# A change to a kernel

A Trainium2 kernel in Tile for eight cores. Each change is traced through the code before it is run; then its result is given, and at the end why.

## The inputs

From the reference program:

~~~python
kernel_name = 'mk_vit_tower_d1_tok_img1024_r4_e381e9'
~~~

The reference program's inputs, by name, type and shape, before any split over the cores:

~~~text
x: bfloat16 [64, 3, 96, 96]
L0_tok_W: bfloat16 [256, 768]
L0_tok_b: bfloat16 [256]
L0_tok_cls_token: bfloat16 [1, 1, 256]
L0_tok_pos_embedding: bfloat16 [1, 37, 256]
L0_attn_Wq: bfloat16 [256, 1024]
L0_attn_bq: bfloat16 [1024]
L0_attn_Wk: bfloat16 [256, 1024]
L0_attn_bk: bfloat16 [1024]
L0_attn_Wv: bfloat16 [256, 1024]
L0_attn_bv: bfloat16 [1024]
L0_attn_Wo: bfloat16 [1024, 256]
L0_attn_bo: bfloat16 [256]
L0_ffn_q_node_w: bfloat16 [15, 256]
L0_ffn_q_node_b: bfloat16 [15]
L0_ffn_q_w1: bfloat16 [16, 256, 64]
L0_ffn_q_b1: bfloat16 [16, 64]
L0_ffn_q_w2: bfloat16 [16, 64, 256]
L0_ffn_q_b2: bfloat16 [16, 256]
L0_ffn_k_node_w: bfloat16 [15, 256]
L0_ffn_k_node_b: bfloat16 [15]
L0_ffn_k_w1: bfloat16 [16, 256, 64]
L0_ffn_k_b1: bfloat16 [16, 64]
L0_ffn_k_w2: bfloat16 [16, 64, 256]
L0_ffn_k_b2: bfloat16 [16, 256]
L0_ffn_v_node_w: bfloat16 [15, 256]
L0_ffn_v_node_b: bfloat16 [15]
L0_ffn_v_w1: bfloat16 [16, 256, 64]
L0_ffn_v_b1: bfloat16 [16, 64]
L0_ffn_v_w2: bfloat16 [16, 64, 256]
L0_ffn_v_b2: bfloat16 [16, 256]
~~~

## The kernel

This version passes the check below.

~~~python
import concourse.bass as bass
import concourse.tile as tile
from concourse import mybir
from concourse.masks import make_identity
from concourse.kernels.custom_comms.mesh import tile_mesh_allgather_device
BF = mybir.dt.bfloat16
F32 = mybir.dt.float32
I32 = mybir.dt.int32
AF = mybir.ActivationFunctionType
OP = mybir.AluOpType
AX = mybir.AxisListType
CORES = ("core_a", "core_b", "hbm")
FFN = ("q", "k", "v")
EPS = 1e-5
MAGIC, K1, K2 = float(0x5F1FFFF9), 2.38924456, 0.703952253
def input_shard_spec():
    return {"x": (CORES, None, None, None)}
def kernel(tc, ins, outs):
    nc = tc.nc
    out = outs[0][:]
    ins = {k: v[:] for k, v in ins.items()}
    vec, act, pe, pool, sp = nc.vector, nc.scalar, nc.tensor, nc.gpsimd, nc.sync
    p = "L0_tok_", "L0_attn_", "L0_ffn_"
    W, Wb, cls, pos = (ins[p[0] + n] for n in ("W", "b", "cls_token", "pos_embedding"))
    A = {n: ins[p[1] + n] for n in ("Wq", "bq", "Wk", "bk", "Wv", "bv", "Wo", "bo")}
    Fi = {f: {n: ins[f"{p[2]}{f}_{n}"] for n in ("node_w", "node_b", "w1", "b1", "w2", "b2")} for f in FFN}
    with tc.sbuf_pool(name="const", bufs=1) as cp, tc.sbuf_pool(name="work", bufs=2) as wp, \
            tc.psum_pool(name="ps", bufs=8) as pp:
        def psum(shape, dt, name):
            return pp.tile(shape, dt, name=name, tag="ps")
        xs = [cp.tile([72, 1536], BF, name=f"xs{h}") for h in range(2)]
        Ws = cp.tile([128, 2, 768], BF, name="Ws")
        rows = cp.tile([18, 128], BF, name="rows")
        posr = cp.tile([128, 256], BF, name="posr")
        bb = cp.tile([128, 256], BF, name="bb")
        zx = cp.tile([128, 512], BF, name="zx")
        ident = cp.tile([128, 128], BF, name="ident")
        vec.memset(zx[:], 0.0)
        pool.memset(posr[:], 0.0)
        pool.memset(bb[:], 0.0)
        make_identity(nc, ident[:])
        for h in range(2):
            sp.dma_start(out=xs[h][:], in_=ins["x"][4 * h:4 * h + 4].rearrange("b c (hp ph) w -> (b c hp) (ph w)", ph=16))
        sp.dma_start(out=Ws[:], in_=W.rearrange("(t p) k -> p t k", p=128))
        dummy = cp.tile([128, 1], F32, name="dummy")
        vec.memset(dummy[:], 1.0)
        dummy2 = cp.tile([128, 1], F32, name="dummy2")
        act.activation(dummy2[:], dummy[:], AF.Exp)
        for i in range(2):
            act.dma_start(out=bb[64 * i + 1:64 * i + 37, :], in_=Wb.partition_broadcast(36))
            act.dma_start(out=bb[64 * i:64 * i + 1, :], in_=cls[0])
            sp.dma_start(out=posr[64 * i:64 * i + 37, :], in_=pos[0])
        ident32 = cp.tile([128, 128], F32, name="ident32")
        vec.tensor_copy(ident32[:], ident[:])
        ones = cp.tile([128, 32], F32, name="ones")
        vec.memset(ones[:], 1.0 / 256.0)
        bc = cp.tile([128, 128], F32, name="bc")
        vec.memset(bc[:], 0.5 * K2 / 32.0)
        gm = cp.tile([128, 4], F32, name="gm")
        vec.memset(gm[:], 0.0)
        for k in range(4):
            vec.memset(gm[32 * k:32 * k + 32, k:k + 1], 1.0)
        H = range(2)
        xT = [cp.tile([128, 2, 3, 4, 64], BF, name=f"xT{h}") for h in H]
        xhi = [cp.tile([128, 2, 8, 64], BF, name=f"xhi{l}") for l in range(2)]
        xlo = [cp.tile([128, 2, 8, 64], BF, name=f"xlo{l}") for l in range(2)]
        k32 = cp.tile([128, 8, 323], F32, name="k32")
        h2 = cp.tile([128, 2, 8, 64], F32, name="h2")
        hidv = [cp.tile([128, 8, 4, 64], BF, name=f"hidv{h}") for h in H]
        q2 = [cp.tile([128, 2, 175], BF, name=f"q2_{h}") for h in H]
        P = [cp.tile([128, 2, 128], BF, name=f"P{h}") for h in H]
        for h in H:
            vec.memset(xT[h][:], 0.0)
        def rowload(q, a, b, src):
            q.dma_start(out=rows[a:b, :], in_=src.rearrange("(t p) -> t p", p=128))
        Wt = {n: cp.tile([128, 2, 1024], BF, name=n) for n in ("Wq", "Wk", "Wv")}
        sp.dma_start(out=Wt["Wv"][:], in_=A["Wv"].rearrange("(c p) n -> p c n", p=128))
        bvb = cp.tile([128, 1024], BF, name="bvb")
        sp.dma_start(out=bvb[:], in_=A["bv"].partition_broadcast(128))
        for n in ("Wq", "Wk"):
            sp.dma_start(out=Wt[n][:], in_=A[n].rearrange("(c p) n -> p c n", p=128))
        posb = cp.tile([128, 256], F32, name="posb")
        pbh = cp.tile([128, 256], BF, name="pbh")
        pbl = cp.tile([128, 256], BF, name="pbl")
        pool.tensor_tensor(posb[:], posr[:], bb[:], OP.add)
        pool.tensor_copy(pbh[:], posb[:])
        pool.tensor_tensor(pbl[:], posb[:], pbh[:], OP.subtract)
        rowload(pool, 0, 8, A["bq"])
        rowload(pool, 8, 16, A["bk"])
        rowload(pool, 16, 18, A["bo"])
        pool.memset(k32[:, :, 296:323], 0.0)
        nws = cp.tile([45, 256], BF, name="nws")
        nbb = cp.tile([128, 45], BF, name="nbb")
        b1s = cp.tile([128, 3, 8], BF, name="b1s")
        b2x = cp.tile([128, 3, 256], BF, name="b2x")
        for i, f in enumerate(FFN):
            pool.dma_start(out=nws[15 * i:15 * i + 15, :], in_=Fi[f]["node_w"])
            pool.dma_start(out=nbb[:, 15 * i:15 * i + 15], in_=Fi[f]["node_b"].partition_broadcast(128))
        pool.memset(b2x[:], 0.0)
        for t in xhi[1:] + xlo[1:]:
            for c in range(2):
                pool.memset(t[:, c, :, 37:64], 0.0)
        for c in range(2):
            pool.memset(h2[:, c, :, 37:64], 0.0)
        for i, f in enumerate(FFN):
            pool.dma_start(out=b1s[:, i, :], in_=Fi[f]["b1"].rearrange("l h -> (l h)").rearrange("(p j) -> p j", j=8))
            pool.dma_start(out=b2x[0:128:8, i, :], in_=Fi[f]["b2"])
        for h in H:
            pool.memset(q2[h][:, :, 148:175], 0.0)
            pool.memset(P[h][:], 0.0)
            for j in range(8):
                pool.memset(hidv[h][:, j, :, 37:64], 0.0)
        Wo = cp.tile([128, 8, 256], BF, name="Wo")
        sp.dma_start(out=Wo[:], in_=A["Wo"].rearrange("(t p) n -> p t n", p=128))
        w1, w2 = {}, {}
        for f in FFN:
            w1[f] = cp.tile([128, 2, 1024], BF, name=f"w1{f}")
            for c in range(2):
                sp.dma_start(out=w1[f][:, c, :].rearrange("p (l h) -> p l h", l=16),
                             in_=Fi[f]["w1"][:, c * 128:(c + 1) * 128, :].rearrange("l p h -> p l h"))
            w2[f] = cp.tile([128, 8, 256], BF, name=f"w2{f}")
            sp.dma_start(out=w2[f][:], in_=Fi[f]["w2"].rearrange("l h o -> (l h) o").rearrange("(p j) o -> p j o", j=8))
        WT = cp.tile([128, 6, 256], BF, name="WT")
        rT = cp.tile([128, 18], F32, name="rT")
        hh = cp.tile([128, 2, 8, 37], F32, name="hh")
        def warm(n):
            d = psum([128, 512], F32, "warm")
            for _ in range(n):
                pe.matmul(d[:], lhsT=zx[:, 0:128], rhs=zx[:], start=True, stop=True)
        xp = [cp.tile([72, 2, 6, 8, 16], BF, name=f"xp{h}") for h in H]
        def relay(h):
            xv = xs[h][:].rearrange("p (ph w) -> p ph w", w=96)
            for hf in range(2):
                vec.tensor_copy(xp[h][:, hf], xv[:, hf * 8:(hf + 1) * 8, :].rearrange("p a (w b) -> p w a b", w=6))
        def xtrans(h):
            pt = psum([128, 2, 6, 72], BF, "pt")
            for hf in range(2):
                for w in range(6):
                    pe.transpose(pt[:, hf, w, :].rearrange("p (c b q) -> p b c q", c=3, b=4), xp[h][:, hf, w].rearrange("p a b -> p (a b)"), ident[0:72, 0:72])
            for hf in range(2):
                dst = xT[h][:, hf].rearrange("p c b n -> p (c b) n")[:, :, 1:37].rearrange("p x (q w) -> p x q w", w=6)
                (vec.tensor_copy, act.copy)[hf](dst, pt[:, hf].rearrange("p w (x q) -> p x q w", q=6))
        def wtrans():
            for t in range(2):
                wps = psum([128, 6, 128], BF, "wps")
                for k in range(6):
                    pe.transpose(wps[:, k, :], Ws[:, t, k * 128:(k + 1) * 128], ident[:])
                (act.copy, vec.tensor_copy)[t](WT[:, :, t * 128:(t + 1) * 128], wps[:])
        def embed(pr):
            h, q = divmod(pr, 2)
            ps = psum([128, 256], F32, "eps")
            for k in range(6):
                c, hf = divmod(k, 2)
                pe.matmul(ps[:], lhsT=xT[h][:, hf, c, 2 * q:2 * q + 2, :].rearrange("p b n -> p (b n)"), rhs=WT[:, k, :], start=k == 0, stop=False)
            pe.matmul(ps[:], lhsT=ident[:], rhs=pbh[:], start=False, stop=False)
            pe.matmul(ps[:], lhsT=ident[:], rhs=pbl[:], start=False, stop=True)
            return ps
        def ln1(h, es):
            st = wp.tile([128, 2, 6], F32, name="bst")
            mv = wp.tile([128, 2, 2], F32, name="mv")
            for q in range(2):
                vec.bn_stats(st[:, q], es[q][:])
                vec.bn_aggr(mv[:, q], st[:, q])
            v, y, t1, r = (wp.tile([128, 2], F32, name=f"l{n}") for n in "vytr")
            vec.tensor_scalar(v[:], mv[:, :, 1], EPS, None, OP.add)
            vec.tensor_scalar(y[:].bitcast(I32), v[:].bitcast(I32), -0.5, MAGIC, OP.mult, OP.add)
            vec.tensor_tensor(t1[:], y[:], y[:], OP.mult)
            vec.tensor_tensor(t1[:], t1[:], v[:], OP.mult)
            vec.scalar_tensor_tensor(y[:], t1[:], K1, y[:], OP.subtract, OP.mult)
            vec.scalar_tensor_tensor(t1[:], y[:], K2 * K2, y[:], OP.mult, OP.mult)
            vec.tensor_tensor(t1[:], t1[:], v[:], OP.mult)
            vec.tensor_scalar(y[:], y[:], 0.5 * K2, None, OP.mult)
            vec.scalar_tensor_tensor(r[:], t1[:], 3.0, y[:], OP.subtract, OP.mult)
            for q in range(2):
                xh = wp.tile([128, 256], F32, name="xh")
                vec.tensor_scalar(xh[:], es[q][:], mv[:, q, 0:1], r[:, q:q + 1], OP.subtract, OP.mult)
                tp = psum([128, 2, 128], F32, "xtp")
                for c in range(2):
                    pe.transpose(tp[:, c], xh[:, c * 128:(c + 1) * 128], ident32[:])
                d = slice(4 * h + 2 * q, 4 * h + 2 * q + 2)
                tv = tp[:].rearrange("p c (i n) -> p c i n", i=2)
                act.copy(xhi[0][:, :, d, :], tv)
                vec.tensor_tensor(xlo[0][:, :, d, :], tv, xhi[0][:, :, d, :], OP.subtract)
        hs = [wp.tile([128, 256], F32, name=f"hs{pr}", bufs=1) for pr in range(4)]
        def htrans(pr):
            tp = psum([128, 2, 128], F32, "htp")
            for c in range(2):
                pe.transpose(tp[:, c], hs[pr][:, c * 128:(c + 1) * 128], ident32[:])
            for c in range(2):
                act.activation(hh[:, c, 2 * pr:2 * pr + 2, :], tp[:, c].rearrange("p (i n) -> p i n", i=2)[:, :, 0:37], AF.Identity, bias=rT[:, 16 + c:17 + c])
        def smalls():
            rps = psum([128, 18], BF, "rps")
            pe.transpose(rps[:], rows[:], ident[0:18, 0:18])
            vec.tensor_copy(rT[:], rps[:])
        def ln_stats(src, g, l):
            n = 37 * g
            sq = wp.tile([128, 2, 4 * g, 37], F32, name=f"sq{g}", bufs=1)
            for t in range(2):
                act.activation(sq[:, t], src(t, 0, 4 * g), AF.Square)
            st = psum([128, 2, g, 37], F32, "st")
            for s in range(2):
                for t in range(2):
                    for k in range(4):
                        rhs = sq[:, t, k * g:(k + 1) * g] if s else src(t, k * g, (k + 1) * g)
                        pe.matmul(st[32 * k:32 * k + 32, s], lhsT=ones[:], rhs=rhs, start=t == 0, stop=t == 1, tile_position=(0, 32 * k))
            st = st[:].rearrange("p s g n -> p s (g n)")
            def tile_(name):
                return wp.tile([128, n], F32, name=f"{name}{g}")
            m, m2, v, y, t1 = tile_("m"), tile_("m2"), tile_("v"), tile_("y"), tile_("t1")
            vec.tensor_copy(m[:], st[:, 0])
            vec.tensor_tensor(m2[:], m[:], m[:], OP.mult)
            vec.scalar_tensor_tensor(v[:], st[:, 1], EPS, m2[:], OP.add, OP.subtract)
            vec.tensor_scalar(y[:].bitcast(I32), v[:].bitcast(I32), -0.5, MAGIC, OP.mult, OP.add)
            vec.tensor_tensor(t1[:], y[:], y[:], OP.mult)
            vec.tensor_tensor(t1[:], t1[:], v[:], OP.mult)
            vec.scalar_tensor_tensor(y[:], t1[:], K1, y[:], OP.subtract, OP.mult)
            vec.scalar_tensor_tensor(t1[:], y[:], K2 * K2, y[:], OP.mult, OP.mult)
            vec.tensor_tensor(t1[:], t1[:], v[:], OP.mult)
            yb = wp.tile([128, 4, n], F32, name=f"yb{g}")
            vec.tensor_tensor(yb[:], y[:].unsqueeze(1).to_broadcast([128, 4, n]), gm[:].unsqueeze(2).to_broadcast([128, 4, n]), OP.mult)
            R = wp.tile([128, 2, 4, n], F32, name=f"R{g}")
            vec.scalar_tensor_tensor(R[:, 0], t1[:].unsqueeze(1).to_broadcast([128, 4, n]), 3.0, yb[:], OP.subtract, OP.mult)
            vec.scalar_tensor_tensor(R[:, 1], m[:].unsqueeze(1).to_broadcast([128, 4, n]), -1.0, R[:, 0], OP.mult, OP.mult)
            return R
        def ln_apply(src, R, g, l, i0):
            bps = [psum([128, 4 * g, 37], F32, f"bps{s}") for s in range(2)]
            for s in range(2):
                pe.matmul(bps[s][:], lhsT=bc[:], rhs=R[:, s], start=True, stop=True)
            xa = wp.tile([128, 2, 4 * g, 37], F32, name=f"xa{g}", bufs=1)
            for t in range(2):
                vec.tensor_tensor(xa[:, t], src(t, 0, 4 * g), bps[0][:], OP.mult)
                vec.tensor_tensor(xa[:, t], xa[:, t], bps[1][:], OP.add)
                d = slice(i0, i0 + 4 * g)
                act.copy(xhi[l][:, t, d, 0:37], xa[:, t])
                vec.tensor_tensor(xlo[l][:, t, d, 0:37], xa[:, t], xhi[l][:, t, d, 0:37], OP.subtract)
        q32 = cp.tile([128, 8, 8, 37], F32, name="q32")
        def qk():
            for t in range(8):
                for nm in ("Wq", "Wk"):
                    ps = psum([128, 8, 37], F32, "qps")
                    n = 0
                    for c in range(2):
                        for xx in (xhi, xlo):
                            pe.matmul(ps[:], lhsT=Wt[nm][:, c, t * 128:(t + 1) * 128], rhs=xx[0][:, c, :, 0:37], start=n == 0, stop=n == 3)
                            n += 1
                    if nm == "Wq":
                        act.activation(q32[:, t], ps[:], AF.Identity, bias=rT[:, t:t + 1])
                    else:
                        vec.tensor_scalar(k32[:, t, 0:296], ps[:].rearrange("p i n -> p (i n)"), rT[:, 8 + t:9 + t], None, OP.add)
        v32 = [cp.tile([128, 1024], F32, name=f"v32_{pr}") for pr in range(4)]
        def vproj(pr):
            for g in range(2):
                ps = psum([128, 512], F32, "vps2")
                n = 0
                for c in range(2):
                    for xx in (xhi, xlo):
                        lt = xx[0][:, c, 2 * pr:2 * pr + 2, :].rearrange("p i n -> p (i n)")
                        pe.matmul(ps[:], lhsT=lt, rhs=Wt["Wv"][:, c, g * 512:(g + 1) * 512], start=n == 0, stop=n == 3)
                        n += 1
                vec.tensor_tensor(v32[pr][:, g * 512:(g + 1) * 512], ps[:], bvb[:, g * 512:(g + 1) * 512], OP.add)
        def scores(pr):
            ps = [psum([128, 8, 37], F32, f"sps{e}") for e in range(2)]
            for t in range(8):
                for i in range(2):
                    a = (2 * pr + i) * 37
                    for e in range(2):
                        r = slice(64 * e, 64 * e + 64)
                        pe.matmul(ps[e][64 * i:64 * i + 64, t, :], lhsT=k32[r, t, a:a + 64], rhs=q32[r, t, 2 * pr + i, :], start=True, stop=True)
            res = []
            for e in range(2):
                s = wp.tile([128, 8, 37], F32, name=f"s32_{e}")
                act.activation(s[:], ps[e][:], AF.Copy, scale=0.125)
                res.append(s)
            return res
        ohi = [cp.tile([128, 8, 4, 37], BF, name=f"ohi{h}") for h in H]
        olo = [cp.tile([128, 8, 4, 37], BF, name=f"olo{h}") for h in H]
        def attnv(pr, s32):
            ps = [psum([128, 8, 37], F32, f"ops{i}") for i in range(2)]
            for t in range(8):
                for i in range(2):
                    for e in range(2):
                        r = slice(64 * i, 64 * i + 37)
                        c0 = (2 * t + e) * 64
                        pe.matmul(ps[i][64 * e:64 * e + 64, t, :], lhsT=v32[pr][r, c0:c0 + 64], rhs=s32[e][r, t, :], start=True, stop=True)
            h, q = divmod(pr, 2)
            for i in range(2):
                act.copy(ohi[h][:, :, 2 * q + i, :], ps[i][:])
                vec.tensor_tensor(olo[h][:, :, 2 * q + i, :], ps[i][:], ohi[h][:, :, 2 * q + i, :], OP.subtract)
        def wo(h):
            for c in range(2):
                ps = psum([128, 4, 37], F32, "wops")
                n = 0
                for t in range(8):
                    for o in (ohi, olo):
                        pe.matmul(ps[:], lhsT=Wo[:, t, c * 128:(c + 1) * 128], rhs=o[h][:, t], start=n == 0, stop=n == 15)
                        n += 1
                vec.tensor_tensor(h2[:, c, 4 * h:4 * h + 4, 0:37], ps[:], hh[:, c, 4 * h:4 * h + 4], OP.add)
        nwT = cp.tile([128, 2, 45], BF, name="nwT")
        nnb = cp.tile([128, 45], F32, name="nnb")
        b1c = cp.tile([128, 3, 8], F32, name="b1c")
        def node_setup():
            nps = psum([128, 2, 46], BF, "nps")
            for c in range(2):
                pe.transpose(nps[:, c, 0:45], nws[:, c * 128:(c + 1) * 128], ident[0:45, 0:45])
            vec.tensor_copy(nwT[:], nps[:, :, 0:45])
            pool.tensor_scalar(nnb[:], nbb[:], -1.0, None, OP.mult)
            pool.tensor_copy(b1c[:], b1s[:])
        def bits(h):
            sps = psum([128, 2, 45], F32, "sp")
            for q in range(2):
                n = 0
                for c in range(2):
                    for xx in (xhi, xlo):
                        a = 4 * h + 2 * q
                        lt = xx[1][:, c, a:a + 2, :].rearrange("p i n -> p (i n)")
                        pe.matmul(sps[:, q, :], lhsT=lt, rhs=nwT[:, c, :], start=n == 0, stop=n == 3)
                        n += 1
            b = wp.tile([128, 6, 15], BF, name="bits")
            vec.tensor_tensor(b[:].rearrange("p (r f) n -> p r (f n)", f=3), sps[:], nnb[:].unsqueeze(1).to_broadcast([128, 2, 45]), OP.is_ge)
            prev = wp.tile([128, 6, 2], BF, name="t1")
            vec.tensor_copy(prev[:, :, 1], b[:, :, 0])
            vec.tensor_scalar(prev[:, :, 0], b[:, :, 0], -1.0, 1.0, OP.mult, OP.add)
            for lv in (1, 2):
                n = 2 ** lv
                cur = wp.tile([128, 6, n, 2], BF, name=f"t{lv + 1}")
                vec.tensor_tensor(cur[:, :, :, 1], prev[:], b[:, :, n - 1:2 * n - 1], OP.mult)
                vec.tensor_tensor(cur[:, :, :, 0], prev[:], cur[:, :, :, 1], OP.subtract)
                prev = cur[:].rearrange("p g n t -> p g (n t)")
            sr = wp.tile([128, 6, 8, 2, 8], BF, name="sr")
            pb = prev.unsqueeze(3).to_broadcast([128, 6, 8, 8])
            vec.tensor_tensor(sr[:, :, :, 1, :], pb, b[:, :, 7:15].unsqueeze(3).to_broadcast([128, 6, 8, 8]), OP.mult)
            vec.tensor_tensor(sr[:, :, :, 0, :], pb, sr[:, :, :, 1, :], OP.subtract)
            return sr
        M = [cp.tile([128, 3, 4, 64], BF, name=f"M{h}") for h in H]
        def mask(h, sr):
            for q in range(2):
                mp = psum([128, 3, 128], BF, "mp")
                for f in range(3):
                    pe.transpose(mp[:, f, :], sr[:, 3 * q + f].rearrange("p a b c -> p (a b c)"), ident[:])
                act.copy(M[h][:, :, 2 * q:2 * q + 2, :].rearrange("p f i n -> p f (i n)"), mp[:])
        k2 = [cp.tile([128, 2, 4, 37], BF, name=f"k2_{h}") for h in H]
        v2 = [cp.tile([128, 256], BF, name=f"v2_{pr}") for pr in range(4)]
        def up(h, i):
            f = FFN[i]
            if f == "v":
                hid = hidv[h][:, :, :, 0:37]
            else:
                hid = wp.tile([128, 8, 4, 37], BF, name="hid")[:]
            rl = wp.tile([128, 8, 4, 37], BF, name="rl")
            w1v = w1[f][:].rearrange("p c (q j) -> p c q j", j=8)
            for j in range(8):
                ps = psum([128, 4, 37], F32, "hps")
                for c in range(2):
                    pe.matmul(ps[:], lhsT=w1v[:, c, :, j], rhs=xhi[1][:, c, 4 * h:4 * h + 4, 0:37], start=c == 0, stop=c == 1)
                if j % 4 == 2:
                    vec.tensor_scalar(rl[:, j], ps[:], b1c[:, i, j:j + 1], 0.0, OP.add, OP.max)
                else:
                    act.activation(rl[:, j], ps[:], AF.Relu, bias=b1c[:, i, j:j + 1])
            return hid, rl
        def domask(h, i, hr):
            hid, rl = hr
            for j in range(8):
                vec.tensor_tensor(hid[:, j], rl[:, j], M[h][:, i, :, 0:37], OP.mult)
        def down(h, i, hr):
            f = FFN[i]
            hid = hr[0]
            if f != "v":
                for c in range(2):
                    ps = psum([128, 4, 37], F32, "ups")
                    pe.matmul(ps[:], lhsT=b2x[:, i, c * 128:(c + 1) * 128], rhs=M[h][:, i, :, 0:37], start=True, stop=False)
                    for j in range(8):
                        pe.matmul(ps[:], lhsT=w2[f][:, j, c * 128:(c + 1) * 128], rhs=hid[:, j], start=False, stop=j == 7)
                    act.copy(q2[h][:, c, 0:148] if f == "q" else k2[h][:, c].rearrange("p i n -> p (i n)"), ps[:].rearrange("p i n -> p (i n)"))
            else:
                for q in range(2):
                    s2 = slice(2 * q, 2 * q + 2)
                    ps = psum([128, 256], F32, "u2ps")
                    pe.matmul(ps[:], lhsT=M[h][:, i, s2, :].rearrange("p i n -> p (i n)"), rhs=b2x[:, i, :], start=True, stop=False)
                    for j in range(8):
                        pe.matmul(ps[:], lhsT=hidv[h][:, j, s2, :].rearrange("p i n -> p (i n)"), rhs=w2[f][:, j, :], start=False, stop=j == 7)
                    (act.copy if q == 0 else vec.tensor_copy)(v2[2 * h + q][:], ps[:])
        ht = [cp.tile([128, 2, 256], F32, name=f"ht{h}") for h in H]
        def h2trans(h):
            for q in range(2):
                a = 4 * h + 2 * q
                tp = psum([128, 256], F32, "tp")
                for c in range(2):
                    pe.transpose(tp[:, c * 128:(c + 1) * 128], h2[:, c, a:a + 2, :].rearrange("p i n -> p (i n)"), ident32[:])
                act.copy(ht[h][:, q], tp[:])
        def softmax(h):
            ps = psum([128, 2, 37], F32, "s2ps")
            for q in range(2):
                for i in range(2):
                    a = (2 * q + i) * 37
                    for c in range(2):
                        pe.matmul(ps[64 * i:64 * i + 64, q, :], lhsT=q2[h][:, c, a:a + 64], rhs=k2[h][:, c, 2 * q + i, :], start=c == 0, stop=c == 1)
            mx = wp.tile([128, 2], F32, name="mx")
            vec.tensor_reduce(mx[:], ps[:], AX.X, OP.max)
            sh = wp.tile([128, 2, 37], F32, name="sh")
            vec.tensor_tensor(sh[:], ps[:], mx[:].unsqueeze(2).to_broadcast([128, 2, 37]), OP.subtract)
            for i in range(2):
                r = slice(64 * i, 64 * i + 64)
                act.activation(P[h][r, :, 64 * i:64 * i + 37], sh[r], AF.Exp, scale=1.0 / 16.0)
            ri = wp.tile([128, 2], F32, name="ri")
            vec.tensor_reduce(ri[:], P[h][:], AX.X, OP.add)
            vec.reciprocal(ri[:], ri[:])
            return ri
        def ptrans(h):
            PT = wp.tile([128, 2, 128], BF, name="PT")
            tp = psum([128, 2, 128], BF, "ptp")
            for q in range(2):
                pe.transpose(tp[:, q], P[h][:, q, :], ident[:])
            vec.tensor_copy(PT[:], tp[:])
            return PT
        ov = out.rearrange("(r hf pr i) n d -> hf pr i n r d", r=8, hf=2, pr=2)
        def final(h, PT, ri, q):
            mine = cp.tile([128, 256], BF, name=f"mine{h}{q}")
            op = psum([128, 256], F32, "fps")
            pe.matmul(op[:], lhsT=PT[:, q], rhs=v2[2 * h + q][:], start=True, stop=True)
            vec.scalar_tensor_tensor(mine[:], op[:], ri[:, q:q + 1], ht[h][:, q], OP.mult, OP.add)
            every = cp.tile([128, 8, 256], BF, name=f"every{h}{q}")
            tile_mesh_allgather_device(tc, every[:], mine[:], "R P F -> S P R F", replica_groups=[list(range(8))])
            for i in range(2):
                sp.dma_start(out=ov[h, q, i], in_=every[64 * i:64 * i + 37])
        srcA = lambda t, a, b: h2[:, t, a:b, 0:37]
        srcB = lambda t, a, b: h2[:, t, 4 + a:4 + b, 0:37]
        warm(6)
        relay(0)
        relay(1)
        xtrans(0)
        warm(1)
        wtrans()
        es = [embed(0), embed(1)]
        ln1(0, es)
        for pr in range(2):
            act.copy(hs[pr][:], es[pr][:])
        xtrans(1)
        es = [embed(2), embed(3)]
        vproj(0)
        ln1(1, es)
        for pr in range(2):
            act.copy(hs[2 + pr][:], es[pr][:])
        vproj(1)
        smalls()
        qk()
        for pr in range(4):
            htrans(pr)
        node_setup()
        s0 = scores(0)
        s1 = scores(1)
        vproj(2)
        attnv(0, s0)
        attnv(1, s1)
        vproj(3)
        s2 = scores(2)
        wo(0)
        s3 = scores(3)
        RA = ln_stats(srcA, 1, 1)
        attnv(2, s2)
        attnv(3, s3)
        ln_apply(srcA, RA, 1, 1, 0)
        wo(1)
        h2trans(0)
        srA = bits(0)
        hq = up(0, 0)
        RB = ln_stats(srcB, 1, 1)
        mask(0, srA)
        domask(0, 0, hq)
        hk = up(0, 1)
        ln_apply(srcB, RB, 1, 1, 4)
        domask(0, 1, hk)
        down(0, 0, hq)
        srB = bits(1)
        down(0, 1, hk)
        hv = up(0, 2)
        mask(1, srB)
        domask(0, 2, hv)
        h2trans(1)
        riA = softmax(0)
        hq = up(1, 0)
        domask(1, 0, hq)
        down(0, 2, hv)
        PT = ptrans(0)
        hk = up(1, 1)
        domask(1, 1, hk)
        down(1, 0, hq)
        final(0, PT, riA, 0)
        final(0, PT, riA, 1)
        down(1, 1, hk)
        hv = up(1, 2)
        domask(1, 2, hv)
        riB = softmax(1)
        PT = ptrans(1)
        down(1, 2, hv)
        final(1, PT, riB, 0)
        final(1, PT, riB, 1)
~~~

## The check

Each version is built for the chip and then run in the instruction-level simulator with its race detector on. The run must end, and the outputs must be finite and agree with the reference within bounds. A version can fail by a data race, a semaphore race, a deadlock, NaN or inf, wrong values, a read of memory that it has not written, or a refusal by the build. The simulator fills memory that was never written with NaN and refuses most reads of bytes that still belong to an earlier tile. Tile gives a tile its slot at its first write; tiles of one tag take their slots in the order in which the code first writes them, while other ready work may be reordered; a deadlock over slots is found when the kernel is built. The race detector takes semaphore waits and drains, with what follows from them, as order. Queue order serves between TensorE's matmuls and transposes, except in the row-tile case below; on another engine it does not order a compute instruction's write after an earlier compute instruction's read, whatever the distance. It also counts as data races, when nothing orders them, two engines on one PSUM bank and 32-partition quadrant, reads included; two matmuls from different row tiles of one tiling mode into one bank and quadrant; and two Pool instructions in which different Q7 cores both read or both write the same 16 partitions, the cores being counted from each operand's start partition. A wait on an engine's compute instruction covers its earlier compute instructions. Most reads of SBUF or PSUM bytes last written under another tensor's name are refused, padding included.

## Change 1, to the kernel above

~~~diff
--- before.py
+++ after.py
@@ -35,21 +35,21 @@
         bb = cp.tile([128, 256], BF, name="bb")
         zx = cp.tile([128, 512], BF, name="zx")
         ident = cp.tile([128, 128], BF, name="ident")
+        vec.memset(bb[:], 0.0)
+        vec.memset(posr[:], 0.0)
         vec.memset(zx[:], 0.0)
-        pool.memset(posr[:], 0.0)
-        pool.memset(bb[:], 0.0)
         make_identity(nc, ident[:])
         for h in range(2):
             sp.dma_start(out=xs[h][:], in_=ins["x"][4 * h:4 * h + 4].rearrange("b c (hp ph) w -> (b c hp) (ph w)", ph=16))
         sp.dma_start(out=Ws[:], in_=W.rearrange("(t p) k -> p t k", p=128))
+        for i in range(2):
+            act.dma_start(out=bb[64 * i + 1:64 * i + 37, :], in_=Wb.partition_broadcast(36))
+            act.dma_start(out=bb[64 * i:64 * i + 1, :], in_=cls[0])
+            pool.dma_start(out=posr[64 * i:64 * i + 37, :], in_=pos[0])
         dummy = cp.tile([128, 1], F32, name="dummy")
         vec.memset(dummy[:], 1.0)
         dummy2 = cp.tile([128, 1], F32, name="dummy2")
         act.activation(dummy2[:], dummy[:], AF.Exp)
-        for i in range(2):
-            act.dma_start(out=bb[64 * i + 1:64 * i + 37, :], in_=Wb.partition_broadcast(36))
-            act.dma_start(out=bb[64 * i:64 * i + 1, :], in_=cls[0])
-            sp.dma_start(out=posr[64 * i:64 * i + 37, :], in_=pos[0])
         ident32 = cp.tile([128, 128], F32, name="ident32")
         vec.tensor_copy(ident32[:], ident[:])
         ones = cp.tile([128, 32], F32, name="ones")
@@ -79,12 +79,6 @@
         sp.dma_start(out=bvb[:], in_=A["bv"].partition_broadcast(128))
         for n in ("Wq", "Wk"):
             sp.dma_start(out=Wt[n][:], in_=A[n].rearrange("(c p) n -> p c n", p=128))
-        posb = cp.tile([128, 256], F32, name="posb")
-        pbh = cp.tile([128, 256], BF, name="pbh")
-        pbl = cp.tile([128, 256], BF, name="pbl")
-        pool.tensor_tensor(posb[:], posr[:], bb[:], OP.add)
-        pool.tensor_copy(pbh[:], posb[:])
-        pool.tensor_tensor(pbl[:], posb[:], pbh[:], OP.subtract)
         rowload(pool, 0, 8, A["bq"])
         rowload(pool, 8, 16, A["bk"])
         rowload(pool, 16, 18, A["bo"])
@@ -152,16 +146,16 @@
             for k in range(6):
                 c, hf = divmod(k, 2)
                 pe.matmul(ps[:], lhsT=xT[h][:, hf, c, 2 * q:2 * q + 2, :].rearrange("p b n -> p (b n)"), rhs=WT[:, k, :], start=k == 0, stop=False)
-            pe.matmul(ps[:], lhsT=ident[:], rhs=pbh[:], start=False, stop=False)
-            pe.matmul(ps[:], lhsT=ident[:], rhs=pbl[:], start=False, stop=True)
+            pe.matmul(ps[:], lhsT=ident[:], rhs=posr[:], start=False, stop=False)
+            pe.matmul(ps[:], lhsT=ident[:], rhs=bb[:], start=False, stop=True)
             return ps
-        def ln1(h, es):
+        def ln1(es):
             st = wp.tile([128, 2, 6], F32, name="bst")
             mv = wp.tile([128, 2, 2], F32, name="mv")
             for q in range(2):
                 vec.bn_stats(st[:, q], es[q][:])
                 vec.bn_aggr(mv[:, q], st[:, q])
-            v, y, t1, r = (wp.tile([128, 2], F32, name=f"l{n}") for n in "vytr")
+            v, y, t1, r, nm = (wp.tile([128, 2], F32, name=f"l{n}") for n in "vytrn")
             vec.tensor_scalar(v[:], mv[:, :, 1], EPS, None, OP.add)
             vec.tensor_scalar(y[:].bitcast(I32), v[:].bitcast(I32), -0.5, MAGIC, OP.mult, OP.add)
             vec.tensor_tensor(t1[:], y[:], y[:], OP.mult)
@@ -171,16 +165,21 @@
             vec.tensor_tensor(t1[:], t1[:], v[:], OP.mult)
             vec.tensor_scalar(y[:], y[:], 0.5 * K2, None, OP.mult)
             vec.scalar_tensor_tensor(r[:], t1[:], 3.0, y[:], OP.subtract, OP.mult)
-            for q in range(2):
-                xh = wp.tile([128, 256], F32, name="xh")
-                vec.tensor_scalar(xh[:], es[q][:], mv[:, q, 0:1], r[:, q:q + 1], OP.subtract, OP.mult)
-                tp = psum([128, 2, 128], F32, "xtp")
-                for c in range(2):
-                    pe.transpose(tp[:, c], xh[:, c * 128:(c + 1) * 128], ident32[:])
-                d = slice(4 * h + 2 * q, 4 * h + 2 * q + 2)
-                tv = tp[:].rearrange("p c (i n) -> p c i n", i=2)
-                act.copy(xhi[0][:, :, d, :], tv)
-                vec.tensor_tensor(xlo[0][:, :, d, :], tv, xhi[0][:, :, d, :], OP.subtract)
+            vec.scalar_tensor_tensor(nm[:], mv[:, :, 0], -1.0, r[:], OP.mult, OP.mult)
+            res = []
+            for q in range(2):
+                xh = wp.tile([128, 256], F32, name=f"xh{q}")
+                act.activation(xh[:], es[q][:], AF.Identity, bias=nm[:, q:q + 1], scale=r[:, q:q + 1])
+                res.append(xh)
+            return res
+        def ln1b(pr, xh):
+            tp = psum([128, 2, 128], F32, "xtp")
+            for c in range(2):
+                pe.transpose(tp[:, c], xh[:, c * 128:(c + 1) * 128], ident32[:])
+            tv = tp[:].rearrange("p c (i n) -> p c i n", i=2)
+            d = slice(2 * pr, 2 * pr + 2)
+            act.copy(xhi[0][:, :, d, :], tv)
+            vec.tensor_tensor(xlo[0][:, :, d, :], tv, xhi[0][:, :, d, :], OP.subtract)
         hs = [wp.tile([128, 256], F32, name=f"hs{pr}", bufs=1) for pr in range(4)]
         def htrans(pr):
             tp = psum([128, 2, 128], F32, "htp")
@@ -265,11 +264,12 @@
                     a = (2 * pr + i) * 37
                     for e in range(2):
                         r = slice(64 * e, 64 * e + 64)
-                        pe.matmul(ps[e][64 * i:64 * i + 64, t, :], lhsT=k32[r, t, a:a + 64], rhs=q32[r, t, 2 * pr + i, :], start=True, stop=True)
+                        pe.matmul(ps[e][64 * i:64 * i + 37, t, :], lhsT=k32[r, t, a:a + 37], rhs=q32[r, t, 2 * pr + i, :], start=True, stop=True)
             res = []
             for e in range(2):
                 s = wp.tile([128, 8, 37], F32, name=f"s32_{e}")
-                act.activation(s[:], ps[e][:], AF.Copy, scale=0.125)
+                act.activation(s[0:37], ps[e][0:37], AF.Copy, scale=0.125)
+                vec.tensor_scalar(s[64:101], ps[e][64:101], 0.125, None, OP.mult)
                 res.append(s)
             return res
         ohi = [cp.tile([128, 8, 4, 37], BF, name=f"ohi{h}") for h in H]
@@ -428,19 +428,21 @@
         relay(0)
         relay(1)
         xtrans(0)
-        warm(1)
         wtrans()
-        es = [embed(0), embed(1)]
-        ln1(0, es)
+        xtrans(1)
+        es = [embed(pr) for pr in range(4)]
+        xh = ln1(es[:2])
+        for pr in range(2):
+            ln1b(pr, xh[pr])
+        xh = ln1(es[2:])
+        vproj(0)
         for pr in range(2):
             act.copy(hs[pr][:], es[pr][:])
-        xtrans(1)
-        es = [embed(2), embed(3)]
-        vproj(0)
-        ln1(1, es)
         for pr in range(2):
-            act.copy(hs[2 + pr][:], es[pr][:])
+            ln1b(2 + pr, xh[pr])
         vproj(1)
+        for pr in range(2, 4):
+            act.copy(hs[pr][:], es[pr][:])
         smalls()
         qk()
         for pr in range(4):
~~~

### Trace

1. The hunks in diff order:
 - Set-up: the memsets of `bb` and `posr` move from Pool to Vector, the `bb` and `posr` DMAs move ahead of `dummy`, and the `posr` load moves from `sp` to `pool`.
 - Removal: `posb`, `pbh`, `pbl` and their three Pool instructions go.
 - `embed`: the last two matmuls take `posr` and `bb` as `rhs`.
 - `ln1`: loses `h`, gains tag `ln` (`nm`), and computes `xh0`/`xh1` on ScalarE. The transposes and the hi/lo split move to `ln1b(pr, xh)`.
 - `scores`: the output and `lhsT` shrink from 64 to 37; the evacuation splits into ScalarE rows 0:37 and VectorE rows 64:101.
 - Main sequence: `warm(1)` goes, all four `embed` tiles are made together, and the `hs` copies move.

2. Set-up. Are all bytes of `posr` and `bb` written before PE reads them? `vec.memset(bb[:], 0.0)` and `vec.memset(posr[:], 0.0)` cover all 128 rows. For i=0 the DMAs write `bb` rows 1:37 and 0:1 and `posr` rows 0:37; for i=1 they write 65:101, 64:65 and 64:101. The three ranges of `bb` and `posr` overlap only their memsets, and Tile adds those waits from the accesses. Rows 37:64 and 101:128 stay zero. The Pool queue issues software-generated DMAs, which are legal for a plain copy. No later line reads `posb`, `pbh` or `pbl`: their only readers were the two matmuls, now changed.

3. `embed`. Both `rhs` operands are [128, 256] and bf16 like `ident`, and the output is [128, 256] fp32, 1 KiB in one bank. The group has eight matmuls: `start=k == 0` first, `stop=True` on the last with `bb`. The identity products are exact in fp32, so PSUM gains pos + b, which is what `pbh + pbl` approximated. Padding rows get zero from the memset `xT` columns plus zero rows, so they remain finite.

4. `ln1` algebra. After the integer trick y is near 1/sqrt(v) in scale; `(t1 - K1) * y` makes it negative; `(t1 - 3) * (y * 0.5*K2)` makes r positive. `nm` is (mean * -1) * r, so `Identity` gives es*r - mean*r, the former (es - mean)*r apart from fp32 rounding. For q=0 and q=1 the operands are `nm[:, q:q+1]` and `r[:, q:q+1]`, both [128, 1] fp32. The Trainium skill's page on ScalarE says that scale and bias may each be an immediate or a per-partition [128,1] pointer, applied as one fused multiply-add before the function, so the operands are legal. A padding row has mean 0, variance 0, v = 1e-5, a finite r, and result 0. The `nm` instruction takes `mv[:, :, 0]` (step 2) and `r`, both SBUF, from partition 0.

5. `ln1b`. For pr=0, `d` is 0:2; pr=1, 2:4; pr=2, 4:6; pr=3, 6:8. These equal the old `4*h + 2*q`. Each write covers all 64 columns of both images, so `xhi[0]` and `xlo[0]` are complete, padding included. The calls pass `xh[pr]` with pr 0,1 both times, and `2 + pr` the second time, matching `es[2:]`. `xh0` and `xh1` have two slots each, one per `ln1` call.
 `vproj(0)` reads images 0:2, written by `ln1b(0)`, which precedes it. `vproj(1)` reads 2:4, written by `ln1b(1)`. `qk()` comes after all four.

6. PSUM slots: can tag `ps` with eight slots deadlock? The first writes run: warm 1, pt 2, wps 3 and 4, pt 5, eps 6 to 9, xtp 10 and 11, vps2 12 and 13, xtp 14 and 15, vps2 16 and 17. Tile 9 needs one of the early slots, and warm has no later reader. At most four `eps` are live at once, and the short tiles beside them are freed by their own evacuations, so a free pool cannot deadlock.
 Under strict rotation, 14 and 15 would reuse the slots of eps 6 and 7, whose last reader `act.copy(hs[0..1])` precedes them. Tiles 16 and 17 would reuse eps 8 and 9, whose last reader `act.copy(hs[2..3])` is written after `vproj(1)`. That copy needs only the finished `eps` and a single-use `hs` tile, no result of `vproj(1)`, so it may be scheduled while PE waits. No cycle in either case. The `hs` tiles are read by `htrans`, after all copies.

7. `scores`, matmul. For pr=0, i=0, a=0: `k32[r, t, 0:37]`; i=1, a=37: 37:74. Middle, pr=2, i=0: 148:185. Last, pr=3, i=1, a=259: 259:296, exactly the end of what `qk` writes. The output rows are 0:37 and 64:101, with K=64 at rows 0 or 64. Do two row tiles meet in a bank? `ps[e]` is one bank of 8*37*4 = 1184 bytes per e, and e alone picks the row tile, so each bank sees one row tile and two column tiles at 0 and 64. M=37 spans two quadrants from either start and stays clear of the other i. Each matmul is its own start/stop group over new columns, so clearing bits loses no partial sum.

8. `scores`, evacuation. ScalarE reads PSUM rows 0:37, quadrants 0 and 1; VectorE reads 64:101, quadrants 2 and 3. The Trainium skill's PSUM page makes a collision a matter of bank and 32-partition quadrant; the sets are disjoint, and Tile serializes same-bank engines anyway. VectorE takes one PSUM input and writes fp32 SBUF from partition 64 in both, so the instruction is legal.
 Does any reader touch the unwritten rows 37:64 or 101:128 of `s`? `attnv` uses `r = slice(64 * i, 64 * i + 37)` for both `v32` and `s32[e]`: rows 0:37 and 64:101. All are written. Slot reuse by `scores(2)` follows `attnv(0)` in the code. The 296:323 memset of `k32` is merely unused.

9. Space. The removed tiles free 1024 + 512 + 512 = 2048 bytes per partition. `xh` with two slots of 1024 becomes `xh0` and `xh1`, adding 2048; `ln` adds two slots of 32, 64 bytes. Adding the tiles up with 32-byte padding, `const` is 173,984 and `work` 36,096, together 210,080 against about 208 KiB. That leaves about 2,700 bytes. What the allgather helper may take is not printed; the change itself adds 64 bytes.

10. Neighbouring engines. Removing the Pool chain takes away one wait before `rowload`, whose DMA targets `rows`, untouched by it. The Vector memset of `bb` now precedes the `act` DMAs, and `dummy`'s activation sits behind their issue on the ACT queue; the memset depends on nothing from ACT, so no cycle arises. In `ln1b` ScalarE and VectorE both read `tp`, but the VectorE instruction also reads `xhi[0]`, so it waits for the copy.

11. Weighing. No step leads to a failure. The riskiest new access is the partly written `s` tile, closed by `r = slice(64 * i, 64 * i + 37)` in `attnv`. Next is the retention of four `eps` tiles, closed by the independence of the `hs` copies. The numbers change only in rounding. Residual doubt lies in the tight space and in tree decisions at a rounding edge. The forecast is a pass.

Verdict before the run: it passes the check (chance of passing: 88 in 100).

### Result

The version passed the check.

## Why change 1 passed

A near version read memory that it had not written, or went out of bounds:

~~~text
concourse.bass_interp.WorkerFailure: Worker process crashed during simulation: 1 (exit code 1), 2 (exit code 1), 3 (exit code 1), 4 (exit code 1), 5 (exit code 1), 6 (exit code 1), 7 (exit code 1), 8 (exit code 1)
Worker 1 raised RuntimeError: Attempt to read data for psum tensor sps0_578 (id: 40) accessed memory that's potentially conflicting with
- qps_534 (line 30, id: 32)
(The other workers' errors are in this exception's `raised`, and on stderr.)
~~~

From that version to this one:

~~~diff
--- before.py
+++ after.py
@@ -269,5 +269,6 @@
             for e in range(2):
                 s = wp.tile([128, 8, 37], F32, name=f"s32_{e}")
-                act.activation(s[:], ps[e][:], AF.Copy, scale=0.125)
+                act.activation(s[0:37], ps[e][0:37], AF.Copy, scale=0.125)
+                vec.tensor_scalar(s[64:101], ps[e][64:101], 0.125, None, OP.mult)
                 res.append(s)
             return res
~~~

The change shrinks the score matmuls to `ps[e][64 * i:64 * i + 37, t, :]`, so with i = 0 and 1 only rows 0:37 and 64:101 of each `sps` tile are written. Rows 37:64 and 101:128 of that slot still belong to whichever `ps` tile held it before.

The near version kept the whole-tile evacuation `act.activation(s[:], ps[e][:], AF.Copy, scale=0.125)`, which reads all 128 rows. Its run stopped on a read of `sps0_578` that meets `qps_534`, a full 128-row projection tile from `qk()`. The rule is the checker's, stated with the check and shown by the message: most reads of bytes last written under another tensor's name are refused, padding included.

This version reads exactly the written rows: `ps[e][0:37]` on ScalarE and `ps[e][64:101]` on VectorE. The same gap then exists in `s`, and it stays unread because `attnv` takes `r = slice(64 * i, 64 * i + 37)` of `s32[e]`. In the earlier kernel the full read was protected by `lhsT=k32[r, t, a:a + 64]`, whose 64-row outputs filled all 128 rows, with the `k32` memset of columns 296:323 feeding the last image.

On a chip. No chip run of this version is shown, and a pass in the simulator leaves that open.

The trace in hindsight. The forecast was right. Steps 7 and 8 decided it: they give the written output rows as 0:37 and 64:101 and the two reads as the same rows, then follow `s` into `attnv`. Step 8 asks only about unwritten rows of `s`; for the PSUM tile the match is stated but the stale rows of its slot are not named as the danger, and the near version's message supplies that. Step 6's tile numbers, recounted, hold. Step 2 is false in "their only readers were the two matmuls": the removed Pool instructions were the only readers of `posb`, and one of them also read `pbh`. Its conclusion stands, since all of those readers are gone. The pass settles the doubts over space, slots and tree decisions in the simulator. Step 9 rested on the unprinted allgather helper.

To carry over. When a matmul's output is narrowed to fewer partitions of a recycled PSUM tile, check that every evacuation reads only the rows still written, and that readers of the evacuated SBUF tile skip the same gap.
